# A change to a kernel

A Trainium2 kernel in raw Bass. Each change is traced through the code before it is run; then its result is given, and at the end why.

## The inputs

From the reference program:

~~~python
kernel_name = 'mk_adj_ffn_d2_adj_r2_e361f4'
~~~

The reference program's inputs, by name, type and shape:

~~~text
x: float32 [4096, 128]
adj: int32 [4096, 4096]
L0_gnn_Wq: float32 [128, 128]
L0_gnn_Wk: float32 [128, 128]
L0_ffn_ln_w: float32 [128]
L0_ffn_ln_b: float32 [128]
L0_ffn_W: float32 [128, 128]
L0_ffn_b: float32 [128]
L1_gnn_Wq: float32 [128, 128]
L1_gnn_bq: float32 [128]
L1_gnn_Wk: float32 [128, 128]
L1_gnn_bk: float32 [128]
L1_gnn_Wv: float32 [128, 128]
L1_gnn_bv: float32 [128]
L1_ffn_W1: float32 [128, 512]
L1_ffn_b1: float32 [512]
L1_ffn_Wg: float32 [512, 8]
L1_ffn_bg: float32 [8]
L1_ffn_Wd: float32 [8, 512, 128]
L1_ffn_bd: float32 [8, 128]
~~~

## The kernel

This version passes the check below. Parts that the changes do not touch are left out, as marked.

~~~python
from contextlib import ExitStack
import concourse.bass as bass
from concourse import mybir
F32 = mybir.dt.float32
F16 = mybir.dt.float16
BF16 = mybir.dt.bfloat16
I32 = mybir.dt.int32
ALU = mybir.AluOpType
ACT = mybir.ActivationFunctionType
AX = mybir.AxisListType
ds = bass.ds
P = 128
N = 4096
D = 128
T = N // P
CHUNK = 512
CHUNKS = N // CHUNK
TPC = CHUNK // P
STEPS = T // 2
ADJ = 4
STEPS_KERNEL = 30
HID = 512
HC = HID // P
E = 8
LN_EPS = 1e-5
COS_EPS = 1e-4
X_PARTS = 4
UNIT = 64.0
SHIFT = 3.5
S_MAX = 7.25
# ... lines 31 to 41 stand in the diff
BLANKS = 8
EARLY = {"ident": D, "wkq_t": 2 * D}
LATE = {"center": D, "unaug": D + 1, "unaug_t": D, "w_ffn_t": D, "wq1": D, "wk1": D, "wv1_t": D, "w1": HID, "lnw": 1,
        "lnb": 1, "bq1": 1, "b1": HC, "wg": HC * E, "bg": TPC * E, "ranks": TPC * E}
ROWS = {"last_row": D, "b_ffn": D, "bv1": D}
class Core:
    def __init__(self, nc, ctx, io):
        self.nc, self.ctx, self.io = nc, ctx, io
    def sb(self, name, shape, dt=F32, ctx=None):
        return (ctx or self.ctx).enter_context(self.nc.sbuf_tensor(name, shape, dt))
# ... lines 52 to 78 left out
def prefetch(k, sp, adj, adj_in):
    for m in range(ADJ):
        sp.dma_start(adj[m][:], k.io["adj_t"][m:m + 1]).then_inc(adj_in[m], 16)
# ... lines 82 to 92 left out
def invert_rows(k, s, pool, g):
# ... lines 94 to 99 left out
    nc.gpsimd.tensor_tensor(padded, var, k.eps[:], ALU.add).then_inc(s["inverting"], 1)
# ... lines 101 to 107 left out
def normalise_a(k, adj, adj_in):
    nc, io = k.nc, k.io
    with ExitStack() as ctx:
# ... lines 111 to 123 left out
        x_stats = row_stats(k, "ax_", ctx)
        block = ctx.enter_context(nc.Block())
        @block.sync
        def _(sp):
            x = io["x"].rearrange("(t p) d -> p t d", p=P)
            for i in range(X_PARTS):
                part = slice(T // X_PARTS * i, T // X_PARTS * (i + 1))
                sp.dma_start(k.x[:, part, :], x[:, part, :]).then_inc(x_in[i], 16)
                if i == 0:
                    sp.dma_start(k.early[:], io["early"]).then_inc(early_in, 16)
            for to, of in ((k.late[:], io["late"]), (k.rows[:], io["rows"]), (k.wd[:], io["wd"])):
                sp.dma_start(to, of).then_inc(k.late_in, 16)
            sp.dma_start(k.bd[0:1, :], io["bd"].rearrange("e d -> (e d)").unsqueeze(0)).then_inc(k.late_in, 16)
            prefetch(k, sp, adj, adj_in)
        @block.vector
        def _(dve):
# ... lines 140 to 157 left out
            def normalise(g, b):
                if past(g, 2):
                    dve.wait_ge(s["ft_ready"], g - 1)
                    dve.wait_ge(s["rows_hi"], g - 1)
                    dve.wait_ge(s["rows_lo"], g - 1)
                dve.wait_ge(x_stats["inverting"], 3 * g + 3)
                for t in range(TPC):
                    last = normalised(k, f[b][:, t, :], g, t)
                last.then_inc(s["f_ready"], 1)
# ... lines 167 to 218 left out
        def _(act):
# ... lines 220 to 234 left out
            def slot(i, b):
# ... lines 236 to 239 left out
                if has(i, 0):
                    act.wait_ge(s["ft_ready"], i + 1)
# ... lines 242 to 246 left out
        def _(pe):
            pe.wait_ge(early_in, 16)
            def keys_queries(g, b):
                pe.wait_ge(s["f_ready"], g + 1)
# ... lines 251 to 254 left out
                last.then_inc(s["ft_ready"], 1)
# ... lines 256 to 262 left out
            def turn(g):
# ... lines 264 to 266 left out
                for t in range(TPC):
                    for w in range(2):
                        last = nc.tensor.transpose(p_t[:, w, P * t:P * t + P], unit[:, 2 * t + w, :], k.ident[:])
# ... lines 270 to 276 left out
def attention(k, tag, adj, adj_in, adj_rows=None):
    nc = k.nc
    is_a = tag == "a_"
    RING = 4
# ... lines 281 to 285 left out
    with ExitStack() as ctx:
        prob = [k.sb(f"{tag}prob{i}", [P, 2 * CHUNK], F32, ctx) for i in range(RING)]
        hi = [k.sb(f"{tag}hi{i}", [P, 2 * CHUNK], F16, ctx) for i in range(RING)]
        lo = [k.sb(f"{tag}lo{i}", [P, 2 * CHUNK], F16, ctx) for i in range(RING)]
        gathered = k.sb(tag + "gathered", [P, CHUNK], F32, ctx)
        small = k.sb(tag + "small", [P, 6, TPC], F32, ctx)
        rows = k.sb(tag + "rows", [P, 4, TPC, D], F32, ctx)
        p_s = [k.ps(f"{tag}p_s{i}", [P, 2 * CHUNK], ctx) for i in range(2)]
        p_o = [k.ps(f"{tag}p_o{i}", [P, CHUNK], ctx) for i in range(2)]
        p_r = k.ps(tag + "p_r", [P, 2, 512], ctx)
        names = ("s_ready", "exp_ready", "masked", "hi_ready", "lo_ready", "lo_pool_ready", "o_ready", "gathered_ready",
                 "r_ready", "post", "row_part", "x_done", *(("split", "split_bd") if is_a else ("elu_exp",)))
# ... lines 298 to 304 stand in the diff
        def wait_split(eng, f, st):
            if st == POOL_STEP:
                eng.wait_ge(s["lo_pool_ready"], f + 1)
# ... lines 308 to 312 left out
        r_row = [p_r[:, t // 2, 129 * (t % 2):129 * (t % 2) + D] for t in range(TPC)]
        den = p_r[:, :, 0:258].rearrange("p b (t e) -> p b t e", e=129)[:, :, :, D]
        @block.sync
        def _(sp):
            def chunk(c, first):
                for q in range(CHUNKS):
                    m = CHUNKS * c + q
                    if first and q < ADJ:
                        continue
                    sp.wait_ge(s["masked"], 2 * (m - ADJ) + 2)
                    sp.dma_start(adj[q % ADJ][:], adj_dram[ds(m, 1)]).then_inc(adj_in[q % ADJ], 16)
            peeled(sp, CHUNKS, chunk)
            if not is_a:
                experts.sync(sp)
# ... lines 327 to 392 left out
        def _(act):
            def exps(f, st):
                act.wait_ge(s["s_ready"], 4 * f + st + 1)
                if exists(f - 1):
                    wait_split(act, f - 1, st)
                nc.scalar.activation(prob[st][:], p_s[st % 2][:], ACT.Exp,
                                     bias=0.0 if is_a else k.shift[:, 0:1],
                                     scale=1.0 / UNIT ** 2 if is_a else k.g_unit[:, 0:1]).then_inc(s["exp_ready"], 1)
            def highs(f, st):
                act.wait_ge(s["masked"], 4 * f + st + 1)
                wait_used(act, f, st)
                nc.scalar.copy(hi[st][:], prob[st][:]).then_inc(s["hi_ready"], 1)
            def elu(c):
                act.wait_ge(s["row_part"], c + 1)
                nc.scalar.activation(rows[:, 2], rows[:, 1], ACT.Exp).then_inc(s["elu_exp"], 1)
# ... lines 408 to 474 left out
        def _(dve):
            def mask(c, q, st):
# ... lines 477 to 480 left out
                nc.vector.scalar_tensor_tensor(prob[st][:], adj[transfer % ADJ][:, st % 2, :], 0.0, prob[st][:],
                                               ALU.is_gt, ALU.mult).then_inc(s["masked"], 1)
            def lows(f, st):
# ... lines 484 to 487 left out
                nc.vector.tensor_tensor(lo[st][:], prob[st][:], hi[st][:], ALU.subtract).then_inc(s["lo_ready"], 1)
            def leave(c, par):
# ... lines 490 to 492 left out
                nc.vector.tensor_copy(gathered[:], p_o[par][:]).then_inc(s["gathered_ready"], 1)
            def tile(c, t):
                return k.x[:, ds(TPC * c + t, 1), :]
            def finish_a(c, part):
# ... lines 497 to 502 left out
                elif part == 1:
                    dve.wait_ge(s["row_part"], 7 * c + 2)
                    nc.vector.tensor_scalar(w, empty, 0.5, 0.5, ALU.mult, ALU.add).then_inc(s["row_part"], 1)
# ... lines 506 to 509 left out
                elif part == 3:
                    dve.wait_ge(s["row_part"], 7 * c + 5)
                    nc.vector.tensor_scalar(x_factor, w_rstd, 1.0, None, ALU.add).then_inc(s["row_part"], 1)
# ... lines 513 to 531 left out
            def finish_b(c, part):
# ... lines 533 to 555 left out
                elif part == 7:
                    dve.wait_ge(s["elu_exp"], c + 1)
                    nc.vector.scalar_tensor_tensor(total, att, 0.0, expo, ALU.max, ALU.add).then_inc(s["x_done"], 1)
                elif part == 8:
                    dve.wait_ge(s["x_done"], 5 * c + 4)
                    nc.vector.scalar_tensor_tensor(x, total, -1.0, x, ALU.add, ALU.add).then_inc(s["x_done"], 1)
# ... lines 562 to 590 left out
def prepare_weights(k):
    nc = k.nc
    with ExitStack() as ctx:
# ... lines 594 to 598 left out
        own, every = (k.sb("w_" + n, [P, 4], F32, ctx) for n in ("own", "every"))
# ... lines 600 to 605 left out
        wg = k.wg[:]
# ... lines 607 to 609 left out
        def _(dve):
# ... lines 611 to 613 left out
            nc.vector.tensor_reduce(own[:, 2:3], wg, AX.X, ALU.max, apply_absolute_value=True).then_inc(s["owned"], 1)
            nc.vector.tensor_reduce(own[:, 3:4], k.w1[:], AX.X, ALU.max, apply_absolute_value=True).then_inc(s["owned"], 1)
            nc.vector.tensor_scalar(bound[:, 1, :], k.b1[:], -1.0, None, ALU.mult).then_inc(s["bounds"], 1)
            nc.vector.tensor_reduce(own[:, 1:2], wd, AX.X, ALU.max, apply_absolute_value=True).then_inc(s["owned"], 1)
# ... lines 618 to 621 left out
            nc.vector.tensor_tensor(bound[:, 0, :], bound[:, 0, :], bound[:, 1, :], ALU.add).then_inc(s["bounds"], 1)
            dve.wait_ge(s["bounds"], 3)
            nc.vector.tensor_reduce(own[:, 0:1], bound[:, 0, :], AX.X, ALU.max).then_inc(s["owned"], 1)
            dve.wait_ge(s["first"], 4)
            nc.vector.tensor_scalar(k.w_ffn[:], p_w[:], D ** 0.5, None, ALU.mult)
            nc.vector.tensor_tensor(row[:, 0, :], p_bias[0:1, :], k.b_ffn[0:1, :], ALU.add).then_inc(s["bias"], 1)
# ... lines 628 to 663 left out
        def _(act):
# ... lines 665 to 667 left out
            nc.scalar.activation(bound[:, 0, :], p_b[:, 0:HC], ACT.Sqrt, scale=float(D)).then_inc(s["rooted"], 1)
        @block.gpsimd
        def _(pool):
            pool.wait_ge(s["owned"], 4)
            nc.gpsimd.partition_all_reduce(every[:], own[:], P, bass.bass_isa.ReduceOp.max).then_inc(s["all_ready"], 1)
        @block.tensor
        def _(pe):
            pe.wait_ge(k.late_in, LOADED)
            pe.wait_ge(s["scaled"], 1)
            nc.tensor.matmul(p_w[:], k.center[:], scaled[:], start=True, stop=True).then_inc(s["first"], 1)
            nc.tensor.matmul(p_bias[0:1, :], k.lnb[:], k.w_ffn_t[:], start=True, stop=True).then_inc(s["first"], 1)
            nc.tensor.matmul(p_qk[:], k.wq1[:], k.wk1[:], start=True, stop=True).then_inc(s["first"], 1)
            nc.tensor.matmul(p_bq[0:1, :], k.bq1[:], k.wk1[:], start=True, stop=True).then_inc(s["first"], 1)
# ... lines 681 to 689 left out
def recurrence(k, x_stats):
# ... lines 691 to 694 left out
    DVE_TILES, POOL_TILES = (2, 3) * (G // 2), (1,) * G
    act_groups = [g for g in range(G) if DVE_TILES[g] + POOL_TILES[g] < TPC]
    UNIT_LAG, LEAVE_LAG = 4, 6
    with ExitStack() as ctx:
# ... lines 699 to 713 left out
        def _(sp):
            sp.dma_start(k.bd_parts[0:3, :], k.bd_three[:].rearrange("o i d -> o (i d)")).then_inc(k.blanked, 16)
            rows = k.sorted.rearrange("(n p) w -> p n w", p=P)
# ... lines 717 to 722 left out
        def _(pe):
            def start(m):
                pe.wait_ge(s["start_ready"], m + 1)
                if m >= YB:
                    pe.wait_ge(s["h_ready"], m - YB + 1)
                nc.tensor.matmul(p_y[m % YB][:], k.ident[:], z_unit[m][:], start=True, stop=True).then_inc(s["y_ready"], 1)
# ... lines 729 to 739 left out
            def linear(n, g):
                pe.wait_ge(s["zt_ready"], n + 1)
                pe.wait_ge(s["h_ready"], n + G - YB + 1)
# ... lines 743 to 759 left out
        def _(act):
# ... lines 761 to 763 left out
            def silus(n, g):
                act.wait_ge(s["h_ready"], n + 1)
# ... lines 766 to 789 left out
        def _(dve):
# ... lines 791 to 794 left out
            def add_tanh(n, g):
                dve.wait_ge(s["tanh_ready"], n + 1)
                nc.vector.scalar_tensor_tensor(h[g % R][:], tanh[g % R][:], 0.01, p_y[g % YB][:], ALU.mult, ALU.add)\
                    .then_inc(s["h_ready"], 1)
# ... lines 799 to 803 left out
            def unit(n, g):
                dve.wait_ge(s["rstd_ready"], n + 1)
                own = DVE_TILES[g]
                nc.vector.tensor_tensor(tiles(z_unit[g])[:, 0:own, :], tiles(z[g])[:, 0:own, :],
                                        stat[g][:, 1, 0:own].unsqueeze(2).broadcast_to([P, own, D]), ALU.mult).then_inc(s["unit_ready"], 1)
# ... lines 809 to 823 left out
            for g in range(G):
                dve.wait_ge(s["y_ready"], ITEMS + g + 1)
                xr = k.x[:, TPC * g:TPC * g + TPC, :]
                nc.vector.tensor_tensor(xr, xr, tiles(p_y[g % YB]), ALU.add).then_inc(s["h_ready"], 1)
                dve.wait_ge(s["h_ready"], ITEMS + g + 1)
                measure_rows(k, x_stats, g)
        @block.gpsimd
        def _(pool):
            def rstds(n, g):
                pool.wait_ge(s["measured"], n + 1)
                nc.gpsimd.tensor_tensor(stat[g][:, 0, :].rearrange("p (a b) -> p a b", b=2), parts[g][:, :, 2:6:3],
                                        k.eps_sum[:].rearrange("p (a b) -> p a b", b=2), ALU.add).then_inc(s["padded"], 1)
# ... lines 836 to 838 left out
            def unit(n, g):
                pool.wait_ge(s["rstd_ready"], n + 1)
                own = slice(DVE_TILES[g], DVE_TILES[g] + POOL_TILES[g])
# ... lines 842 to 849 left out
def normalise_b(k, x_stats, adj, adj_in):
    nc = k.nc
    with ExitStack() as ctx:
# ... lines 853 to 870 left out
        def _(dve):
            for i in range(2):
                nc.vector.memset(f[i][:, :, D - 1:D], 1.0).then_inc(s["preset"], 1)
            def slot(i, b):
                if has(i, 0):
                    if past(i, 2):
                        dve.wait_ge(s["ft_ready"], i - 1)
                        dve.wait_ge(s["rows_hi"], i - 1)
                        dve.wait_ge(s["rows_lo"], i - 1)
                    dve.wait_ge(x_stats["inverting"], 3 * i + 3)
                    for t in range(TPC):
                        last = normalised(k, f[b][:, t, 0:D - 1], i, t, D - 1)
                    last.then_inc(s["f_ready"], 1)
# ... lines 884 to 911 left out
        def _(act):
            def slot(i, b):
                if has(i, 0):
                    act.wait_ge(s["ft_ready"], i + 1)
# ... lines 916 to 929 left out
        def _(pe):
            pe.wait_ge(s["preset"], 2)
            def slot(i, b):
                if has(i, 0):
                    pe.wait_ge(s["f_ready"], i + 1)
# ... lines 935 to 938 left out
                    last.then_inc(s["ft_ready"], 1)
# ... lines 940 to 1019 left out
def row_maxima(k):
    nc = k.nc
    LIFT = 384.0
    with ExitStack() as ctx:
# ... lines 1024 to 1030 left out
        p_s = k.ps("m_p_s", [P, 2 * CHUNK], ctx)
# ... lines 1032 to 1041 left out
        def _(sp):
            with sp.If(wide(sp)):
                with sp.Fori(0, TRANSFERS) as m:
                    sp.wait_ge(s["adj_free"], 2 * m + 1)
                    sp.dma_start(adj[:], k.io["adj_t"][ds(m, 1)]).then_inc(s["adj_in"], 16)
# ... lines 1047 to 1069 left out
        def _(act):
            with act.If(wide(act)):
                act.wait_ge(s["lift_set"], 1)
                nc.scalar.activation(lifted[:, 0:1], lift[:], ACT.Identity).then_inc(s["s_free"], 1)
                with act.Fori(0, CHUNKS) as c:
                    with act.Fori(0, STEPS) as st:
# ... lines 1076 to 1078 left out
                        nc.scalar.activation(lifted[:], p_s[:], ACT.Identity, bias=lift[:, 0:1]).then_inc(s["s_free"], 1)
# ... lines 1080 to 1082 left out
        def _(dve):
            with dve.If(wide(dve)):
# ... lines 1085 to 1087 left out
                with dve.Fori(0, CHUNKS) as c:
                    nc.vector.memset(run[:], 0.0).then_inc(s["run_step"], 1)
                    with dve.Fori(0, STEPS // 2) as q:
                        for half in range(2):
# ... lines 1092 to 1095 left out
                            nc.vector.scalar_tensor_tensor(masked[:], adj[:, half, :], 0.0, lifted[:], ALU.is_gt,
# ... lines 1097 to 1106 left out
                    nc.vector.tensor_scalar(top[:, 1, :], top[:, 0, :], -LIFT, -1.0, ALU.add, ALU.mult)\
                        .then_inc(s["top_step"], 1)
                    dve.wait_ge(s["top_step"], 4 * c + 2)
                    nc.vector.scalar_tensor_tensor(top[:, 2, :], top[:, 0, :], 0.0, top[:, 1, :], ALU.is_gt,
# ... lines 1111 to 1114 left out
                    nc.vector.tensor_copy(unit[:, :, D - 1], top[:, 2, :]).then_inc(s["unit_ready"], 1)
                    dve.wait_ge(s["q_hi"], c + 1)
                    nc.vector.tensor_tensor(k.mov_lo[:, ds(CHUNK * c, CHUNK)], p_q[:], k.mov_hi[:, ds(CHUNK * c, CHUNK)],
                                            ALU.subtract)
# ... lines 1119 to 1125 stand in the diff
        room = ADJ * 4 * CHUNK // width
        self.pack = [flat[:, width * c:width * c + width].rearrange("p (t w) -> p t w", w=ROW) for c in range(room)]
        self.pack += [k.sb(f"x_pack{c}", [P, TPC, ROW], F32, ctx) for c in range(room, CHUNKS)]
        self.f_hi = [k.mov_hi[:, CHUNK * i:CHUNK * i + CHUNK] for i in range(2)]
        self.f_lo = [k.mov_lo[:, CHUNK * i:CHUNK * i + CHUNK] for i in range(2)]
        self.hid = [[prob[2 * i + h // 2][:, CHUNK * (h % 2):CHUNK * (h % 2) + CHUNK] for h in range(HC)] for i in range(2)]
        self.hid_hi, self.hid_lo = ([[m[:, CHUNK * (HC * i + h):CHUNK * (HC * i + h + 1)] for h in range(HC)] for i in range(2)]
                                    for m in (k.sta_hi, k.sta_lo))
        self.logit = k.sb("x_logit", [P, TPC, E], F32, ctx)
        self.shifted = [k.sb(f"x_shifted{i}", [P, TPC, E], F32, ctx) for i in range(2)]
        self.expo = k.sb("x_expo", [P, TPC, E], F32, ctx)
        self.chosen = k.sb("x_chosen", [P, 2, TPC, E], F32, ctx)
        self.one_hot = [k.sb(f"x_one_hot{i}", [P, TPC, E], BF16, ctx) for i in range(2)]
        self.red = k.sb("x_red", [P, 5, TPC], F32, ctx)
        self.place = k.sb("x_place", [P, 2, TPC, E], F32, ctx)
# ... lines 1141 to 1162 stand in the diff
        self.sent = [k.sem(f"x_sent{i}", ctx) for i in range(SETS)]
        self.got_in = [k.sem(f"x_got_in{i}", ctx) for i in range(self.RING)]
        self.stored = [k.sem(f"x_stored{i}", ctx) for i in range(2)]
    def stored_by(self, q):
        return 16 * sum(SPANS[q % 2:q + 1:2])
    def sync(self, sp):
        k, s, ring = self.k, self.s, self.RING
        for q in range(GROUPS):
# ... lines 1171 to 1177 stand in the diff
            for t in range(SPANS[q]):
                j = STARTS[q] + t
                row = sp.value_load(self.routed[0:1, j:j + 1], min_val=0, max_val=E * REGION)
                sp.dma_start(self.got[q % ring][:, t, :], k.sorted[ds(row, P), :]).then_inc(self.got_in[q % ring], 16)
    def got_by(self, q):
        return 16 * sum(SPANS[q % self.RING:q + 1:self.RING])
    def first_rows(self, pe, steps):
        k, s, nc = self.k, self.s, self.k.nc
        pe.wait_ge(s["f_ready"], 1)
        for t in range(TPC):
            last = nc.tensor.transpose(self.p_ft[0][:, P * t:P * t + P], self.pack[0][:, t, 0:D], k.ident[:])
        last.then_inc(s["ft_ready"], 1)
        pe.wait_ge(self.attended["exp_ready"], steps)
    def tensor(self, pe):
        k, s, nc = self.k, self.s, self.k.nc
        def turn_rows(n):
            if n < CHUNKS:
                pe.wait_ge(s["f_ready"], n + 1)
                rows, count = self.pack[n], TPC
            else:
                q = n - CHUNKS
                pe.wait_ge(self.got_in[q % self.RING], self.got_by(q))
                rows, count = self.got[q % self.RING], SPANS[q]
            if n > 1:
                pe.wait_ge(s["ft_lo"], n - 1)
            for t in range(count):
                last = nc.tensor.transpose(self.p_ft[n % 2][:, P * t:P * t + P], rows[:, t, 0:D], k.ident[:])
            last.then_inc(s["ft_ready"], 1)
        def layer(n, h):
            if h == 0:
                pe.wait_ge(s["ft_lo"], n + 1)
            wide = slice(0, P * (TPC if n < CHUNKS else SPANS[n - CHUNKS]))
            hi, lo, out = self.f_hi[n % 2][:, wide], self.f_lo[n % 2][:, wide], self.p_h[h][:, wide]
            if n > 0:
                pe.wait_ge(s["gelu_ready"], HC * (n - 1) + h + 1)
            w_hi, w_lo = (w[:, P * h:P * h + P] for w in (k.w1_hi, k.w1_lo))
            nc.tensor.matmul(out, w_hi, hi, start=True, stop=False)
            nc.tensor.matmul(out, w_hi, lo, start=False, stop=False)
            nc.tensor.matmul(out, w_lo, hi, start=False, stop=True).then_inc(s["h_ready"], 1)
# ... lines 1217 to 1232 stand in the diff
            hot = self.one_hot[c % 2]
            for t in range(TPC + 1):
                if t < TPC:
                    nc.tensor.matmul(self.p_rank[:, t, :], k.before_row[:], hot[:, t, :], start=True, stop=(t == 0))
                for u in range(t):
                    last = nc.tensor.matmul(self.p_rank[:, t, :], k.ones_bf[:], hot[:, u, :], start=(t == TPC and u == 0),
                                            stop=(u == t - 1))
            last.then_inc(s["rank_ready"], 1)
        def products(q):
            own = [ds(pe.value_load(self.order[0:1, j:j + 1], min_val=0, max_val=(E - 1) * D), D)
                   for j in range(STARTS[q], STARTS[q + 1])]
            pe.wait_ge(s["lo_ready"], HC * (q + 1))
# ... lines 1245 to 1251 stand in the diff
                out, tile = self.p_y[q % 2][:, t, :], slice(P * t, P * t + P)
                nc.tensor.matmul(out, k.ones_bf[0:3, :], k.bd_parts[0:3, own[t]], start=True, stop=False)
                for h in range(HC):
                    hi, lo = self.hid_hi[q % 2][h][:, tile], self.hid_lo[q % 2][h][:, tile]
                    w_hi, w_lo = (w[:, h, :, :].rearrange("p e d -> p (e d)")[:, own[t]] for w in (k.wd_hi, k.wd_lo))
                    nc.tensor.matmul(out, hi, w_hi, start=False, stop=False)
                    nc.tensor.matmul(out, hi, w_lo, start=False, stop=False)
                    last = nc.tensor.matmul(out, lo, w_hi, start=False, stop=(h == HC - 1))
# ... lines 1260 to 1262 left out
        pe.wait_ge(self.attended["post"], CHUNKS)
        for c in range(CHUNKS):
            if c + 2 < CHUNKS:
                turn_rows(c + 2)
            elif c == CHUNKS - 1:
                turn_rows(CHUNKS)
# ... lines 1269 to 1283 stand in the diff
                turn_rows(CHUNKS + q + 2)
            products(q)
    def scalar(self, act, elu):
        k, s, nc = self.k, self.s, self.k.nc
        def front(n):
            act.wait_ge(s["ft_ready"], n + 1)
            if n > 1:
                act.wait_ge(s["h_ready"], HC * (n - 1))
            wide = slice(0, P * (TPC if n < CHUNKS else SPANS[n - CHUNKS]))
            nc.scalar.copy(self.f_hi[n % 2][:, wide], self.p_ft[n % 2][:, wide]).then_inc(s["ft_hi"], 1)
# ... lines 1294 to 1300 stand in the diff
            nc.scalar.activation(self.hid[n % 2][h][:, wide], self.p_h[h][:, wide], ACT.Gelu, bias=k.b1[:, h:h + 1],
                                 scale=k.e_unit[:, 3:4]).then_inc(s["gelu_ready"], 1)
        def highs(q, h):
            n = CHUNKS + q
            act.wait_ge(s["gelu_ready"], HC * n + h + 1)
            if q > 1 and h == 0:
                act.wait_ge(s["y_ready"], q - 1)
            wide = slice(0, P * SPANS[q])
            nc.scalar.activation(self.hid_hi[q % 2][h][:, wide], self.hid[n % 2][h][:, wide], ACT.Copy,
                                 scale=k.e_scale[:, 0:1]).then_inc(s["hi_ready"], 1)
        def exps(c):
            act.wait_ge(s["shifts"], c + 1)
            if c > 0:
                act.wait_ge(s["weighing"], 2 * c - 1)
            nc.scalar.activation(self.expo[:], self.shifted[c % 2][:], ACT.Exp).then_inc(s["exps"], 1)
        front(0)
        for h in range(HC):
            gelu(0, h)
# ... lines 1319 to 1336 stand in the diff
                gelu(n, 0)
                gelu(n, 1)
            highs(q, 0)
            gelu(n, 2)
            highs(q, 1)
            gelu(n, 3)
            highs(q, 2)
# ... lines 1344 to 1349 stand in the diff
        tall, count, prefix, line, past_e, past_n = self.tall, self.count, self.prefix, self.line, self.past_e, self.past_n
        def wide(a):
            return a.unsqueeze(2).broadcast_to([P, TPC, E])
        def rows(c):
            dve.wait_ge(self.x_stats["inverting"], 3 * c + 3)
            for t in range(TPC):
                last = normalised(k, self.pack[c][:, t, 0:D], c, t)
            last.then_inc(s["f_ready"], 1)
        def rows_low(n):
            dve.wait_ge(s["ft_hi"], n + 1)
            if n > 1:
                dve.wait_ge(s["h_ready"], HC * (n - 1))
# ... lines 1362 to 1367 stand in the diff
                                    k.bg, ALU.add).then_inc(s["logits"], 1)
            dve.wait_ge(s["logits"], c + 1)
            nc.vector.tensor_reduce(red[:, 0, :], logit[:], AX.X, ALU.max).then_inc(s["choosing"], 1)
            dve.wait_ge(s["choosing"], 4 * c + 1)
            if c > 1:
                dve.wait_ge(s["exps"], c - 1)
            nc.vector.tensor_tensor(self.shifted[c % 2][:], logit[:], wide(red[:, 0, :]), ALU.subtract).then_inc(s["shifts"], 1)
            nc.vector.tensor_tensor(chosen[:, 0], logit[:], wide(red[:, 0, :]), ALU.is_equal).then_inc(s["choosing"], 1)
            dve.wait_ge(s["choosing"], 4 * c + 2)
            nc.vector.tensor_tensor(chosen[:, 1], chosen[:, 0], k.ranks[:], ALU.mult).then_inc(s["choosing"], 1)
            dve.wait_ge(s["choosing"], 4 * c + 3)
            nc.vector.tensor_reduce(red[:, 1, :], chosen[:, 1], AX.X, ALU.max).then_inc(s["choosing"], 1)
            dve.wait_ge(s["choosing"], 4 * c + 4)
            if c > 1:
                dve.wait_ge(s["rank_ready"], c - 1)
# ... lines 1383 to 1389 stand in the diff
                                    ALU.add).then_inc(s["placing"], 1)
            dve.wait_ge(s["placing"], self.placed(c) + 1)
            nc.vector.tensor_tensor(taken, taken, self.p_rank[:, TPC, :], ALU.add).then_inc(s["taken"], 1)
            nc.vector.tensor_tensor(place[:, 1], place[:, 0], self.one_hot[c % 2][:], ALU.mult).then_inc(s["placing"], 1)
            dve.wait_ge(s["placing"], self.placed(c) + 2)
            nc.vector.tensor_reduce(red[:, 4, :], place[:, 1], AX.X, ALU.add).then_inc(s["placing"], 1)
            dve.wait_ge(s["placing"], self.placed(c) + 3)
            nc.vector.tensor_copy(self.to_place[c][:], red[:, 4, :])
        def weigh(c):
            dve.wait_ge(s["exps"], c + 1)
            nc.vector.tensor_reduce(red[:, 2, :], expo[:], AX.X, ALU.add).then_inc(s["weighing"], 1)
            dve.wait_ge(s["weighing"], 2 * c + 1)
            nc.vector.reciprocal(red[:, 3, :], red[:, 2, :]).then_inc(s["weighing"], 1)
            dve.wait_ge(s["weighing"], 2 * c + 2)
            nc.vector.tensor_copy(self.pack[c][:, :, TAG], k.tags[:, TPC * c:TPC * c + TPC])
# ... lines 1405 to 1421 stand in the diff
            dve.wait_ge(s["placing"], done + 4)
            nc.vector.tensor_tensor(prefix[:], k.upto[:], count[:, 1, :].unsqueeze(1).broadcast_to([P, E, E]), ALU.mult)\
                .then_inc(s["placing"], 1)
            dve.wait_ge(s["placing"], done + 5)
            nc.vector.tensor_reduce(count[:, 2, :], prefix[:], AX.X, ALU.add).then_inc(s["placing"], 1)
            dve.wait_ge(s["placing"], done + 6)
            nc.vector.tensor_tensor(past_e[:], count[:, 2, :].unsqueeze(1).broadcast_to([P, TILES, E]),
                                    k.kth[:].unsqueeze(2).broadcast_to([P, TILES, E]), ALU.is_le).then_inc(s["placing"], 1)
            dve.wait_ge(s["placing"], done + 7)
            nc.vector.tensor_reduce(line[:, 1, :], past_e[:], AX.X, ALU.add).then_inc(s["placing"], 1)
            nc.vector.tensor_tensor(past_n[:], past_e[:], count[:, 1, :].unsqueeze(1).broadcast_to([P, TILES, E]), ALU.mult)\
                .then_inc(s["placing"], 1)
            dve.wait_ge(s["placing"], done + 9)
# ... lines 1435 to 1446 stand in the diff
            dve.wait_ge(s["hi_ready"], HC * q + h + 1)
            some = slice(0, P * SPANS[q])
            nc.vector.scalar_tensor_tensor(self.hid_lo[q % 2][h][:, some], self.hid[n % 2][h][:, some], k.e_scale[:, 0:1],
                                           self.hid_hi[q % 2][h][:, some], ALU.mult, ALU.subtract).then_inc(s["lo_ready"], 1)
        def send_back(q):
# ... lines 1452 to 1454 left out
            nc.vector.tensor_copy(self.to_row[par][:, 0:SPANS[q]], got[:, 0:SPANS[q], TAG])
            dve.wait_ge(s["y_ready"], q + 1)
            for t in range(SPANS[q]):
                nc.vector.scalar_tensor_tensor(self.done[par][:, t, :], self.p_y[par][:, t, :], got[:, t, GATE:GATE + 1],
                                               got[:, t, D:2 * D], ALU.mult, ALU.add).then_inc(s["done"], 1)
# ... lines 1460 to 1467 stand in the diff
        for part in range(3):
            finish(CHUNKS - 1, part)
        rows_low(1)
        rows(2)
# ... lines 1472 to 1479 stand in the diff
                finish(CHUNKS - 1, 3)
            elif c == 1:
                finish(CHUNKS - 1, 4)
# ... lines 1483 to 1497 stand in the diff
            if 0 < q < GROUPS - 1:
                rows_low(CHUNKS + q + 1)
            lows(q, HC - 1)
            if q == 0:
                places(CHUNKS - 1)
                weigh(CHUNKS - 1)
                table(SETS - 1)
            if q > 0:
                send_back(q - 1)
# ... lines 1507 to 1513 stand in the diff
            nc.gpsimd.tensor_copy(self.pack[c][:, :, D:2 * D], k.x[:, TPC * c:TPC * c + TPC, :]).then_inc(s["x_copied"], 1)
        def send(c):
            pool.wait_ge(s["x_copied"], c + 1)
            pool.wait_ge(s["f_ready"], c + 1)
# ... lines 1518 to 1524 stand in the diff
                pool.wait_ge(s["done"], STARTS[q] + t + 1)
                nc.gpsimd.indirect_dma_start(k.io["out"], bass.IndirectOffsetOnAxis(self.to_row[par][:, t:t + 1], 0),
                                             self.done[par][:, t, :], None, bounds_check=N - 1, oob_is_err=False)\
                    .then_inc(self.stored[par], 16)
        pool.wait_ge(k.blanked, 16 * (BLANKS + 1))
        pool.wait_ge(self.attended["masked"], masks // 2)
        copy_x(0)
        copy_x(1)
        invert_rows(k, self.x_stats, pool, CHUNKS - 1)
# ... lines 1534 to 1537 left out
        for q in range(GROUPS):
            store(q)
        for q in (GROUPS - 2, GROUPS - 1):
            pool.wait_ge(self.stored[q % 2], self.stored_by(q))
def build(nc, io):
    with ExitStack() as ctx:
        k = Core(nc, ctx, io)
        k.x = k.sb("x_rows", [P, T, D])
        k.row_hi, k.row_lo = (k.sb(n, [P, T, D], F16) for n in ("row_hi", "row_lo"))
        k.mov_hi, k.mov_lo = (k.sb(n, [P, N], F16) for n in ("mov_hi", "mov_lo"))
        k.sta_hi, k.sta_lo = (k.sb(n, [P, N], F16) for n in ("sta_hi", "sta_lo"))
        k.x_stats = k.sb("x_stats", [P, T // 2, 6])
        k.rstd, k.empty = (k.sb(n, [P, T]) for n in ("rstd", "empty"))
        k.early = k.sb("early", [P, sum(EARLY.values())])
        k.late = k.sb("late", [P, sum(LATE.values())])
        k.rows = k.sb("rows", [1, sum(ROWS.values())])
# ... lines 1554 to 1556 left out
        k.ident, k.wkq_t, k.center, k.unaug, k.unaug_t = (packed[n] for n in ("ident", "wkq_t", "center", "unaug", "unaug_t"))
        k.w_ffn_t, k.wq1, k.wk1, k.wv1_t, k.w1 = (packed[n] for n in ("w_ffn_t", "wq1", "wk1", "wv1_t", "w1"))
        k.lnw, k.lnb, k.bq1, k.b1, k.wg, k.bg = (packed[n] for n in ("lnw", "lnb", "bq1", "b1", "wg", "bg"))
        k.last_row, k.b_ffn, k.bv1 = (packed[n] for n in ("last_row", "b_ffn", "bv1"))
        k.ranks = packed["ranks"].rearrange("p (t e) -> p t e", e=E)
# ... lines 1562 to 1584 left out
        k.region = k.sb("region", [P, E])
        k.sorted = nc.dram_tensor("sorted_rows", (E * REGION + P, ROW), F32, kind="Internal").ap()
# ... lines 1587 to 1596 left out
        with ExitStack() as span:
            x_stats = row_stats(k, "rx_", span)
            recurrence(k, x_stats)
            adj, adj_in, adj_rows = adjacency(k, "b_", span)
# ... lines 1601 to 1606 left out
def kernel(**inputs):
# ... lines 1608 to 1626 left out
    early, late, rows = (np.concatenate([parts[n] for n in names], axis=1) for names in (EARLY, LATE, ROWS))
# ... lines 1628 to 1636 left out
    io = {n: nc.dram_tensor("in_" + n, v.shape, mybir.dt.from_np(v.dtype), kind="ExternalInput").ap()
          for n, v in arrays.items()}
    io["out"] = nc.dram_tensor("out_x", (N, D), F32, kind="ExternalOutput").ap()
# ... lines 1640 to 1642 left out
~~~

## The check

Each version is built for the chip and then run in the instruction-level simulator with its race detector on. The run must end, and the outputs must be finite and agree with the reference within bounds. A version can fail by a data race, a semaphore race, a deadlock, NaN or inf, wrong values, a read of memory that it has not written, or a refusal by the build. The simulator fills memory that was never written with NaN and refuses most reads of bytes that still belong to an earlier tile.

## Change 1, to the kernel above

~~~diff
--- before.py
+++ after.py
@@ -31,11 +31,14 @@
 REGION = N
 ROW = 2 * D + 4
 TAG, GATE = 2 * D, 2 * D + 1
-SETS = 2
-HALF = CHUNKS // SETS
-TILES = T // SETS + E - 1
-SPANS = [4, 4, 4, 4, 4, 3] + [4, 4, 4, 4, 4, 2, 1]
-FIRST_B = 6
+SET_CHUNKS = (3, 5)
+SETS = len(SET_CHUNKS)
+SET_OF = [0] * SET_CHUNKS[0] + [1] * SET_CHUNKS[1]
+SET_ROW = (0, CHUNK * SET_CHUNKS[0])
+SET_TILES = [TPC * n + E - 1 for n in SET_CHUNKS]
+MOST, TILES = TPC * max(SET_CHUNKS), max(SET_TILES)
+SPANS = [4, 4, 4, 4, 3] + [4, 4, 4, 4, 4, 4, 2, 1]
+FIRST_B = 5
 STARTS = [sum(SPANS[:q]) for q in range(len(SPANS) + 1)]
 GROUPS = len(SPANS)
 NOWHERE = 2.0 * N
@@ -298,7 +301,7 @@
         s = {n: k.sem(tag + n, ctx) for n in names}
         x_stats = row_stats(k, tag, ctx)
         if not is_a:
-            experts = Experts(k, ctx, x_stats, s, adj_rows, prob, rows, p_s, p_o, p_r)
+            experts = Experts(k, ctx, x_stats, s, adj_rows, prob, rows, gathered, p_s, p_o, p_r)
         block = ctx.enter_context(nc.Block())
         def exists(f):
             return not isinstance(f, int) or f >= 0
@@ -1119,7 +1122,7 @@
                     dve.wait_ge(s["unit_ready"], c + 1)
 class Experts:
     RING = 4
-    def __init__(self, k, ctx, x_stats, attended, adj_rows, prob, rows, p_s, p_o, p_r):
+    def __init__(self, k, ctx, x_stats, attended, adj_rows, prob, rows, gathered, p_s, p_o, p_r):
         self.k, self.x_stats, self.attended = k, x_stats, attended
         flat = adj_rows[:].rearrange("p a b c -> p (a b c)").bitcast(F32)
         width = TPC * ROW
@@ -1141,22 +1144,23 @@
         self.to_place = [k.sb(f"x_to_place{i}", [P, TPC], I32, ctx) for i in range(CHUNKS)]
         self.first = k.sb("x_first", [P, SETS, E], F32, ctx)
         self.taken = k.sb("x_taken", [P, SETS, E], F32, ctx)
-        self.tall = k.sb("x_tall", [P, E, T // SETS], F32, ctx)
+        self.tall = k.sb("x_tall", [P, E, MOST], F32, ctx)
         self.count = k.sb("x_count", [P, 3, E], F32, ctx)
         self.prefix = k.sb("x_prefix", [P, E, E], F32, ctx)
         self.past_e = k.sb("x_past_e", [P, TILES, E], F32, ctx)
         self.past_n = k.sb("x_past_n", [P, TILES, E], F32, ctx)
         self.line = k.sb("x_line", [P, 5, TILES], F32, ctx)
-        self.order, self.routed = (k.sb("x_" + n, [P, SETS * TILES], I32, ctx) for n in ("order", "routed"))
+        self.order, self.routed = (k.sb("x_" + n, [P, sum(SET_TILES)], I32, ctx) for n in ("order", "routed"))
         self.got = [k.sb(f"x_got{i}", [P, TPC, ROW], F32, ctx) for i in range(self.RING)]
         self.done = [rows[:, i] for i in range(2)]
         self.to_row = [k.sb(f"x_to_row{i}", [P, TPC], I32, ctx) for i in range(2)]
         self.p_h = [p_s[h // 2][:, CHUNK * (h % 2):CHUNK * (h % 2) + CHUNK] for h in range(HC)]
         self.p_ft = [p[:] for p in p_o]
         self.p_y = [p_r[:, i, :].rearrange("p (t d) -> p t d", t=TPC) for i in range(2)]
-        self.p_l = p_r[:, 0, 0:TPC * E].rearrange("p (t e) -> p t e", e=E)
-        self.p_rank = p_r[:, 1, 0:(TPC + 1) * E].rearrange("p (t e) -> p t e", e=E)
-        names = ("f_ready", "ft_ready", "ft_hi", "ft_lo", "h_ready", "gelu_ready", "l_ready", "logits", "shifts", "exps",
+        self.logit_t, self.p_lt = gathered, p_r[0:E, 0, :]
+        self.p_l = p_r[:, 1, 0:TPC * E].rearrange("p (t e) -> p t e", e=E)
+        self.p_rank = p_r[:, 1, TPC * E:(2 * TPC + 1) * E].rearrange("p (t e) -> p t e", e=E)
+        names = ("f_ready", "ft_ready", "ft_hi", "ft_lo", "h_ready", "gelu_ready", "lt_ready", "lt_copied", "l_ready", "logits", "shifts", "exps",
                  "choices", "choosing", "placing", "weighing", "x_copied", "rank_ready", "weighed", "taken", "table",
                  "hi_ready", "lo_ready", "y_ready", "done")
         self.s = {n: k.sem("x_" + n, ctx) for n in names}
@@ -1171,7 +1175,7 @@
             part = 0 if q < FIRST_B else 1
             if q in (0, FIRST_B):
                 sp.wait_ge(s["table"], part + 1)
-                sp.wait_ge(self.sent[part], 16 * T // SETS)
+                sp.wait_ge(self.sent[part], 16 * TPC * SET_CHUNKS[part])
             if q >= ring:
                 sp.wait_ge(s["done"], STARTS[q - ring + 1])
                 sp.wait_ge(s["ft_ready"], CHUNKS + q - ring + 1)
@@ -1217,16 +1221,21 @@
         def hidden(n):
             for h in range(HC):
                 layer(n, h)
-        def logits(c, t):
-            if t == 0:
-                pe.wait_ge(s["gelu_ready"], HC * (c + 1))
-                if c > 0:
-                    pe.wait_ge(s["logits"], c)
-            for h in range(HC):
-                last = nc.tensor.matmul(self.p_l[:, t, :], self.hid[c % 2][h][:, P * t:P * t + P], k.wg[:, E * h:E * h + E],
-                                        start=(h == 0), stop=(h == HC - 1))
-            if t == TPC - 1:
-                last.then_inc(s["l_ready"], 1)
+        def logits(c, h):
+            pe.wait_ge(s["gelu_ready"], HC * c + h + 1)
+            if h == 0 and c > 0:
+                pe.wait_ge(s["lt_copied"], c)
+            last = nc.tensor.matmul(self.p_lt, k.wg[:, E * h:E * h + E], self.hid[c % 2][h], start=(h == 0), stop=(h == HC - 1))
+            if h == HC - 1:
+                last.then_inc(s["lt_ready"], 1)
+        def turn_logits(c):
+            pe.wait_ge(s["lt_copied"], c + 1)
+            pe.wait_ge(s["taken"], c + 1)
+            if c > 0:
+                pe.wait_ge(s["logits"], c)
+            for t in range(TPC):
+                last = nc.tensor.transpose(self.p_l[:, t, :], self.logit_t[0:E, P * t:P * t + P], k.ident[0:E, 0:E])
+            last.then_inc(s["l_ready"], 1)
         def ranks(c):
             pe.wait_ge(s["choices"], c + 1)
             pe.wait_ge(s["taken"], c + 1)
@@ -1245,7 +1254,7 @@
             if q > 1:
                 pe.wait_ge(s["done"], STARTS[q - 1])
             if q == 0:
-                pe.wait_ge(s["logits"], CHUNKS)
+                pe.wait_ge(s["lt_copied"], CHUNKS)
             if q == 1:
                 pe.wait_ge(s["taken"], CHUNKS + 1)
             for t in range(SPANS[q]):
@@ -1269,15 +1278,22 @@
                 turn_rows(CHUNKS + 1)
             for i in range(TPC):
                 layer(c + 1, i)
+                if i == 1 and c > 0:
+                    turn_logits(c - 1)
                 logits(c, i)
-                if i == 1 and c > 0:
-                    ranks(c - 1)
+            if c > 0:
+                ranks(c - 1)
         for q in range(GROUPS):
-            if q + 1 < GROUPS:
+            if q == 0:
+                layer(CHUNKS + 1, 0)
+                layer(CHUNKS + 1, 1)
+                turn_logits(CHUNKS - 1)
+                layer(CHUNKS + 1, 2)
+                layer(CHUNKS + 1, 3)
+                ranks(CHUNKS - 1)
+                pe.wait_ge(s["table"], 1)
+            elif q + 1 < GROUPS:
                 hidden(CHUNKS + q + 1)
-            if q == 0:
-                pe.wait_ge(s["table"], 1)
-                ranks(CHUNKS - 1)
             if q == FIRST_B:
                 pe.wait_ge(s["table"], 2)
             if q + 2 < GROUPS:
@@ -1294,7 +1310,7 @@
         def gelu(n, h):
             act.wait_ge(s["h_ready"], HC * n + h + 1)
             if 1 < n < CHUNKS + 2:
-                act.wait_ge(s["l_ready"], n - 1)
+                act.wait_ge(s["lt_ready"], n - 1)
             elif n > 1:
                 act.wait_ge(s["lo_ready"], HC * (n - 2 - CHUNKS) + h + 1)
             wide = slice(0, P * (TPC if n < CHUNKS else SPANS[n - CHUNKS]))
@@ -1319,18 +1335,20 @@
             if h == 1:
                 front(1)
         for c in range(CHUNKS - 1):
-            front(c + 2)
-            if c > 0:
-                exps(c - 1)
+            if c + 2 < CHUNKS:
+                front(c + 2)
+            if c > 1:
+                exps(c - 2)
             for h in range(HC):
                 gelu(c + 1, h)
             if c == 1:
                 elu(CHUNKS - 1)
+        front(CHUNKS)
         front(CHUNKS + 1)
-        exps(CHUNKS - 2)
+        exps(CHUNKS - 3)
         gelu(CHUNKS, 0)
         gelu(CHUNKS, 1)
-        exps(CHUNKS - 1)
+        exps(CHUNKS - 2)
         for q in range(GROUPS):
             n = CHUNKS + q
             if q > 0:
@@ -1344,6 +1362,8 @@
             if 0 < q < GROUPS - 1:
                 front(n + 1)
             highs(q, 3)
+            if q == 0:
+                exps(CHUNKS - 1)
     def vector(self, dve, leave, finish):
         k, s, nc = self.k, self.s, self.k.nc
         logit, expo, chosen, red, place = self.logit, self.expo, self.chosen, self.red, self.place
@@ -1362,6 +1382,9 @@
             some = slice(0, P * (TPC if n < CHUNKS else SPANS[n - CHUNKS]))
             nc.vector.tensor_tensor(self.f_lo[n % 2][:, some], self.p_ft[n % 2][:, some], self.f_hi[n % 2][:, some],
                                     ALU.subtract).then_inc(s["ft_lo"], 1)
+        def copy_logits(c):
+            dve.wait_ge(s["lt_ready"], c + 1)
+            nc.vector.tensor_copy(self.logit_t[0:E, :], self.p_lt).then_inc(s["lt_copied"], 1)
         def choose(c):
             dve.wait_ge(s["l_ready"], c + 1)
             nc.vector.tensor_tensor(logit[:].rearrange("p t e -> p (t e)"), self.p_l.rearrange("p t e -> p (t e)"),
@@ -1383,7 +1406,7 @@
             nc.vector.tensor_tensor(self.one_hot[c % 2][:], chosen[:, 1], wide(red[:, 1, :]), ALU.is_equal)\
                 .then_inc(s["choices"], 1)
         def places(c):
-            taken = self.taken[:, c // HALF]
+            taken = self.taken[:, SET_OF[c]]
             dve.wait_ge(s["rank_ready"], c + 1)
             dve.wait_ge(s["taken"], c + 1)
             nc.vector.tensor_tensor(place[:, 0], self.p_rank[:, 0:TPC, :], taken.unsqueeze(1).broadcast_to([P, TPC, E]),
@@ -1405,17 +1428,19 @@
             nc.vector.tensor_scalar(self.pack[c][:, :, GATE], red[:, 3, :], k.e_back[:, 0:1], None, ALU.mult)\
                 .then_inc(s["weighed"], 1)
         def table(part):
-            own = slice(TILES * part, TILES * part + TILES)
-            done = 3 * HALF * (part + 1) + self.TABLE * part
-            dve.wait_ge(s["taken"], HALF * (part + 1) + 1)
+            first = sum(SET_TILES[:part])
+            own, some = slice(first, first + SET_TILES[part]), slice(0, SET_TILES[part])
+            chunks = sum(SET_CHUNKS[:part + 1])
+            done = 3 * chunks + self.TABLE * part
+            dve.wait_ge(s["taken"], chunks + 1)
             if part > 0:
                 dve.wait_ge(s["placing"], done)
             nc.vector.tensor_tensor(count[:, 0, :], self.taken[:, part], self.first[:, part], ALU.subtract)\
                 .then_inc(s["placing"], 1)
             nc.vector.tensor_scalar(line[:, 0, :], k.kth[:], float(P), None, ALU.mult).then_inc(s["placing"], 1)
             dve.wait_ge(s["placing"], done + 2)
-            nc.vector.tensor_tensor(tall[:], count[:, 0, :].unsqueeze(2).broadcast_to([P, E, T // SETS]),
-                                    line[:, 0, 0:T // SETS].unsqueeze(1).broadcast_to([P, E, T // SETS]), ALU.is_gt)\
+            nc.vector.tensor_tensor(tall[:], count[:, 0, :].unsqueeze(2).broadcast_to([P, E, MOST]),
+                                    line[:, 0, 0:MOST].unsqueeze(1).broadcast_to([P, E, MOST]), ALU.is_gt)\
                 .then_inc(s["placing"], 1)
             dve.wait_ge(s["placing"], done + 3)
             nc.vector.tensor_reduce(count[:, 1, :], tall[:], AX.X, ALU.add).then_inc(s["placing"], 1)
@@ -1435,12 +1460,12 @@
             nc.vector.tensor_reduce(line[:, 2, :], past_n[:], AX.X, ALU.add).then_inc(s["placing"], 1)
             nc.vector.scalar_tensor_tensor(line[:, 3, :], line[:, 1, :], float(REGION), line[:, 0, :], ALU.mult, ALU.add)\
                 .then_inc(s["placing"], 1)
-            nc.vector.tensor_scalar(self.order[:, own], line[:, 1, :], float(E - 1), float(D), ALU.min, ALU.mult)
+            nc.vector.tensor_scalar(self.order[:, own], line[:, 1, some], float(E - 1), float(D), ALU.min, ALU.mult)
             dve.wait_ge(s["placing"], done + 11)
             nc.vector.scalar_tensor_tensor(line[:, 4, :], line[:, 2, :], -float(P), line[:, 3, :], ALU.mult, ALU.add)\
                 .then_inc(s["placing"], 1)
             dve.wait_ge(s["placing"], done + 12)
-            nc.vector.tensor_scalar(self.routed[:, own], line[:, 4, :], float(REGION // SETS * part), float(E * REGION),
+            nc.vector.tensor_scalar(self.routed[:, own], line[:, 4, some], float(SET_ROW[part]), float(E * REGION),
                                     ALU.add, ALU.min).then_inc(s["table"], 1)
         def lows(q, h):
             n = CHUNKS + q
@@ -1460,8 +1485,8 @@
         rows(0)
         rows(1)
         for part in range(SETS):
-            nc.vector.tensor_scalar(self.first[:, part], k.region[:], float(REGION // SETS * part), None, ALU.add)
-            last = nc.vector.tensor_scalar(self.taken[:, part], k.region[:], float(REGION // SETS * part), None, ALU.add)
+            nc.vector.tensor_scalar(self.first[:, part], k.region[:], float(SET_ROW[part]), None, ALU.add)
+            last = nc.vector.tensor_scalar(self.taken[:, part], k.region[:], float(SET_ROW[part]), None, ALU.add)
         last.then_inc(s["taken"], 1)
         leave(CHUNKS - 1, 1)
         rows_low(0)
@@ -1472,8 +1497,18 @@
         for c in range(CHUNKS):
             nc.vector.memset(self.pack[c][:, :, GATE + 1:ROW], 0.0)
         for c in range(CHUNKS):
+            if c > 0:
+                copy_logits(c - 1)
             if c + 2 < CHUNKS:
                 rows_low(c + 2)
+            if c == CHUNKS - 1:
+                rows_low(CHUNKS)
+                rows_low(CHUNKS + 1)
+            if c > 1:
+                places(c - 2)
+                weigh(c - 2)
+            if c > 0:
+                choose(c - 1)
             if c + 3 < CHUNKS:
                 rows(c + 3)
             if c == 0:
@@ -1483,15 +1518,12 @@
             elif c == 2:
                 for part in range(7, 10):
                     finish(CHUNKS - 1, part)
-            if c == CHUNKS - 1:
-                rows_low(CHUNKS)
-                rows_low(CHUNKS + 1)
-            if c > 0:
-                places(c - 1)
-                weigh(c - 1)
-            if c % HALF == 0 and c > 0:
-                table(c // HALF - 1)
-            choose(c)
+            if c == SET_CHUNKS[0] + 1:
+                table(0)
+        copy_logits(CHUNKS - 1)
+        places(CHUNKS - 2)
+        weigh(CHUNKS - 2)
+        choose(CHUNKS - 1)
         for q in range(GROUPS):
             for h in range(HC - 1):
                 lows(q, h)
@@ -1507,7 +1539,7 @@
         send_back(GROUPS - 1)
     TABLE = 12
     def placed(self, c):
-        return 3 * c + self.TABLE * (c // HALF)
+        return 3 * c + self.TABLE * SET_OF[c]
     def gpsimd(self, pool, masks):
         k, s, nc = self.k, self.s, self.k.nc
         def copy_x(c):
@@ -1518,7 +1550,7 @@
             pool.wait_ge(s["weighed"], c + 1)
             for t in range(TPC):
                 nc.gpsimd.indirect_dma_start(k.sorted, bass.IndirectOffsetOnAxis(self.to_place[c][:, t:t + 1], 0),
-                                             self.pack[c][:, t, :], None).then_inc(self.sent[c // HALF], 16)
+                                             self.pack[c][:, t, :], None).then_inc(self.sent[SET_OF[c]], 16)
         def store(q):
             par = q % 2
             for t in range(SPANS[q]):
~~~

### Trace

1. Hunks in diff order:
- Constants: sets of 3 and 5 chunks, `SET_ROW = (0, 1536)`, `SET_TILES = [19, 27]`, `MOST` 20, `TILES` 27, new `SPANS`, `FIRST_B` 5.
- `gathered` is passed to `Experts`.
- Buffers: `tall`, `order` and `routed` are resized. `logit_t` is `gathered`. `p_lt` is bank 0 of `p_r`, partitions 0-7. `p_l` (columns 0-31) and `p_rank` (columns 32-71) share bank 1. Semaphores `lt_ready` and `lt_copied` are new.
- sync: new `sent` count.
- PE: `logits(c, h)` is transposed, `turn_logits` is new, and `ranks` moves.
- ACT: `gelu` waits on `lt_ready`, `exps` comes one turn later, `front(8)` moves after the loop.
- DVE: `copy_logits` is new; places, weigh, choose and table move; `placed` and the Pool `sent` index use `SET_OF`.

2. Sizes. Set 0 has 4·4+3 = 19 tiles. Set 1 has 6·4+2+1 = 27. The sum is 46, matching `sum(SET_TILES)`. `STARTS[5]` = 19 is the start of set 1 in `order`. The slices `line[:, 1, some]` are 19 and 27 wide, as `own` is. `k.kth` is made in left-out lines; its use beside `[P, TILES, E]` needs width `TILES`, and whether it is sized by that name is not printed. Growth is 128 + 2·128 + 80 = 464 bytes per partition, which is small; the total cannot be formed.

3. Do the two sets overlap in `sorted`? Set 0 holds at most 1536 rows per expert from offset 0. 1536 is 12 tiles of 128, so even a rounded-up last tile ends by row 1536. Set 1 starts there with at most 2560 rows and ends at 4096 = `REGION`. Surplus tiles have all 8 experts past, so `routed` is at least 8·4096 before the `min` with `E * REGION`. `MOST` = 20 covers 2560/128. No overlap.

4. Placing counts. Set 0: places 0..2 give 9. `table(0)` runs at c == 4, after `places(2)` in that same turn and before `places(3)` at c = 5. Its increments are count0, line0, tall, count1, prefix, count2, past_e, line1, past_n, line2, line3, line4: 12 = `TABLE`. `placed(3)` = 9+12 = 21, as needed. `table(1)`: done = 24+12 = 36, and `taken` 9 follows `places(7)`. `sent[0]` reaches 16·12 = 192 and `sent[1]` 320, equal to the waits.

5. Operands. `matmul(p_lt, wg[:, 8 columns], hid)`: K=128, M=8, N=512, one bank, output from partition 0. The transpose takes `logit_t[0:8, 128]` with `ident[0:8, 0:8]` to `[128, 8]`, all fp32. The DVE copy is fp32 PSUM to SBUF. All are legal. The bias add then sees the layout [P, t, e] as before.

6. Accumulation bits. The `p_lt` group stays open across `layer` calls and `turn_logits`. Does anything clear its bits? The Trainium skill's PSUM page says a first matmul clears the whole bank in the quadrants it writes. `layer` writes `p_s`, while transposes and ranks write bank 1; bank 0 gets only `p_lt` until `products(0)`. In bank 1, `turn_logits` and `ranks` are each whole in PE order, and within ranks a tile's group closes before the next starts. Clean.

7. Bank collisions. Same bank and quadrant by two engines is an error, so bank 1 needs care now that `p_l` joined it. Can `turn_logits(c)` meet `places(c-1)` reading `p_rank`? It waits `taken >= c+1`. The initial 1 plus places 0..c-1 gives c+1, raised by the last `p_rank` read, and the first read was already waited on through `placing`. Can it meet `choose(c-1)`? `logits >= c` closes that. `ranks(c)` waits `choices >= c+1`, after the `p_l` read. `products(1)` waits `taken` 9. Bank 0: `logits(c, 0)` waits `lt_copied >= c`, and `products(0)` waits `lt_copied` 8. Attention's own use of `p_r` ends by `attended["post"]`.

8. `gathered` reuse. Could `copy_logits(0)` overwrite rows that PE still transposes for attention? It waits `lt_ready` 1. That comes from PE matmuls issued after those transposes, and the TensorE page says matmuls complete in program order; PE also waited `post` = 8. Could `copy_logits(c)` overwrite what `turn_logits(c-1)` reads? DVE ran `choose(c-1)` one turn earlier, and that waits `l_ready >= c`. At the tail, `choose(6)` in turn 7 precedes `copy_logits(7)`. Ordered.

9. `hid`: `gelu(n)` for n = 2..9 waits `lt_ready` n-1, which is logits(n-2). n = 9 waits 8. Readers of slot n%2 are done; n = 10 on uses `lo_ready` as before. `expo`: `exps(c)` waits `weighing` 2c-1, the reduce of c-1. `shifted` and `one_hot`: `choose(c)` waits `exps` c-1 and `rank_ready` c-1, and `places(c-2)` has already run on DVE (turn c, with `choose(c)` in turn c+1).

10. Deadlock, first turns. PE turn 0: logits(0,·) gives `lt_ready` 1. DVE turn 0 is `rows_low(2)`, `rows(3)`, `finish(CHUNKS - 1, 3)`. DVE turn 1 is `copy_logits(0)`, `rows_low(3)`, `choose(0)`, `rows(4)`, `finish(CHUNKS - 1, 4)`. PE turn 1: layer(2,0) needs `ft_lo` 3 (DVE turn 0) and `gelu_ready` 5 (ACT turn 0); logits(1,0) needs `lt_copied` 1; then `turn_logits(0)` needs `taken` 1. `choose(0)` passes, and `ranks(0)` follows. ACT turn 1's elu waits for DVE finish parts in turn 1, which come after `choose(0)`; that choose needs only ACT turn 0. DVE turn 2: `weigh(0)` needs `exps(0)` in ACT turn 2, after `front(4)`, whose `turn_rows(4)` needs `f_ready` 5 (`rows(4)`, DVE turn 1) and `ft_lo` 3. No cycle.

11. Middle turn 5. DVE: `copy_logits(4)` (PE turn 4), `rows_low(7)` (front(7), ACT turn 5), `places(3)` (`rank_ready` 4, PE turn 4), `weigh(3)` (exps(3), ACT turn 5, shifts 4 from turn 4), `choose(4)` (`turn_logits(4)` in PE turn 5, `taken` 5 from `places(3)`). Every edge goes back or forward in the same turn without closing.

12. Last turn. PE turn 7: `turn_rows(8)` and `turn_rows(9)` need gathers of set 0, whose table was made in DVE turn 4. ACT finishes gelu(7), then front(8) and front(9); `h_ready` 28 and 32 come from PE turn 6 or earlier. DVE: `copy_logits(6)`, `rows_low(8)`, `rows_low(9)`, `places(5)`, `weigh(5)` (`exps(5)` follows front(9)), `choose(6)` (`turn_logits(6)`, after layer(8,1) with `gelu_ready` 30).

13. Tail. `copy_logits(7)` needs `lt_ready` 8, the end of PE turn 7. `places(6)` needs ranks(6). `weigh(6)` needs exps(6), after gelu(8,1) and shifts 7. `choose(7)` needs `turn_logits(7)`: layer(9,0) and layer(9,1) want `gelu_ready` 33 and 34, both before exps(6) on ACT; `taken` 8 is from `places(6)`. Layer(9,2) and layer(9,3) want 35 and 36; ACT's highs and gelu(8,2..3) need nothing of DVE's choose. `exps(7)` then meets shifts 8 and weighing 13. DVE's lows(0,·), then `places(7)` after ranks(7), `weigh(7)`, `table(1)`: open.

14. Groups. `turn_rows(13)` at q = 3 is the first of set 1; `table(1)` ran at DVE q = 0, and the ring wait for gather 5, `STARTS[2]`, comes from `send_back(1)` at DVE q = 2. PE's `table` 2 wait at q = 5 is already met.

15. No fault was found. The riskiest access is the `p_l` transpose into the bank of `p_rank`, closed by `pe.wait_ge(s["taken"], c + 1)` with the `logits` wait; next is the reuse of `gathered`, closed by `choose`'s `l_ready` wait. What remains uncertain is left-out code using `kth` or the old names. The forecast is a pass.

Verdict before the run: it passes the check (chance of passing: 87 in 100).

### Result

The version passed the check. It also gave the right result on a Trainium2 chip.

## Why change 1 passed

A near version deadlocked:

~~~text
DeadlockException: Deadlock detected!
simulate(): machine quiescent with 11 timeline(s) still parked — deadlock:
  Core 0: DVE waits for ACT, ACT waits for PE, PE waits for DVE.
  The program has branches, so an instruction said to be still to come may never run.
  Core 0: DVE is stuck at I-13758 (TensorReduce, kernel.py:1421): x_exps (Sem233) is 4 and must be >= 5. ACT I-12028 (Activation, kernel.py:1331) would add 1, but comes 4 instructions after I-12024, where ACT is stuck; 3 more instructions would add to it.
[cut]
~~~

From that version to this one:

~~~diff
--- before.py
+++ after.py
@@ -1336,5 +1336,6 @@
                 front(1)
         for c in range(CHUNKS - 1):
-            front(c + 2)
+            if c + 2 < CHUNKS:
+                front(c + 2)
             if c > 1:
                 exps(c - 2)
@@ -1343,4 +1344,5 @@
             if c == 1:
                 elu(CHUNKS - 1)
+        front(CHUNKS)
         front(CHUNKS + 1)
         exps(CHUNKS - 3)
~~~

The change delays `choose`, `weigh` and `exps` by one turn. In turn 6 DVE runs `places(4)`, `weigh(4)`, `choose(5)`. PE ends the turn with `ranks(5)`, needing `choices` 6 from `choose(5)`, and only then, in turn 7, runs `turn_rows(8)`, which raises `ft_ready` to 9.

The near version ran `front(c + 2)` unguarded, so ACT turn 6 began with `front(8)`, waiting for that 9 ahead of `exps(4)`. `weigh(4)` needs `exps` 5. The message reports DVE at a TensorReduce with `x_exps` 4, needing 5, and a DVE, ACT, PE, DVE cycle. The PE wait is not printed; it is likely `choices` in `ranks(5)`.

Here `if c + 2 < CHUNKS:` skips it and `front(CHUNKS)` follows the loop. `exps(4)` and `gelu(7, h)` go first, `weigh(4)` and `choose(5)` proceed, and PE reaches `turn_rows(8)`.

The same early `front(8)` stood in the kernel before the change. There `choose(5)` ran in DVE turn 5 behind `weigh(4)`, fed by `exps(4)` in ACT turn 5, so `ranks(5)` had its choices.

The deciding rule comes from the code and message: waits on in-order queues must not form a cycle.

The trace in hindsight. The forecast was right. Step 12 comes nearest: it records "front(8) and front(9)" after gelu(7), but turn 6, where the near version stops, was never walked. Step 15 ranks bank 1 and `gathered` as riskiest and omits this.

Step 1 is false in "`tall`, `order` and `routed` are resized": the latter two stay at 2·23 = 19+27 = 46 entries; `past_e`, `past_n` and `line` grow from 23 to 27.

Step 10 says "that choose needs only ACT turn 0". `choose(0)` is queued behind `rows_low(3)`, which waits `ft_hi` 4 from `front(3)` in ACT turn 1. `front(3)` precedes `elu`, so no cycle forms.

The pass settles the `kth` width left open in step 2: `k.kth[:]` feeds `line[:, 0, :]`, so it grew from 23 to 27 columns too, and step 2's growth of 464 bytes leaves out its 16. Step 8's use of `post` leans partly on left-out attention lines.

To carry over. When a software pipeline delays some stages by one turn, walk the last turns of every engine's queue as well as a middle one. For each stage issued ahead, check that its producer is not in a later turn of an engine that waits for work queued behind it.
